# A change to a kernel

A Trainium2 kernel in raw Bass. Each change is traced through the code before it is run; then its result is given, and at the end why.

## The inputs

The reference program's inputs, by name, type and shape:

~~~text
L0_attn_x: float32 [2, 1024, 256]
L0_attn_weight_qkv: float32 [3072, 256]
L0_attn_weight_proj: float32 [256, 2048]
L0_ffn_SU_ug: float32 [256]
L0_ffn_SU_dp: float32 [1024]
L0_ffn_Wscale_ug: float32 [2048]
L0_ffn_Wscale_dp: float32 [256]
L0_ffn_W_up: float32 [1024, 256]
L0_ffn_W_gate: float32 [1024, 256]
L0_ffn_W_down: float32 [256, 1024]
L0_c: float32 [2, 256]
L0_wmod: float32 [256, 1536]
~~~

## The kernel

This version passes the check below. Parts that the changes do not touch are left out, as marked.

~~~python
import numpy as np
import concourse.bass as bass
from concourse import mybir
from contextlib import ExitStack
F32 = mybir.dt.float32
F32R = mybir.dt.float32r
ALU = mybir.AluOpType
ACT = mybir.ActivationFunctionType
AX = mybir.AxisListType
P = 128
B, SEQ, HID = 2, 1024, 256
NKV, QPG, D = 4, 4, 128
INTER = 1024
KH = HID // P
NT = SEQ // P
NM = INTER // P
CH = 512
CT = CH // P
NC_B = SEQ // CH
LP = 2
QB = 32
NQ = P // QB
WIDE = SEQ + P
WHOLE = 2
NP = NT // LP
GW = (QPG + 1) * D
GV = 2 * D
NV = NT // 2
SCALE = float(D) ** -0.5
EPS = 1e-5
MASKED = -1e30
TURNS = B * NKV
NW = NT // 2
WINDOWS = [(NT - 1 - p, p) for p in range(NW)]
HEAD = 3
UNITS = []
for big, small in WINDOWS:
    UNITS += [(big, j) for j in range(HEAD)] + [(small, j) for j in range(small + 1)] + [(big, j) for j in range(HEAD, big + 1)]
NU = len(UNITS)
LAST = {i: max(n for n, u in enumerate(UNITS) if u[0] == i) for i in range(NT)}
SCORED = [i for pair in WINDOWS for i in pair]
FINISHED = [i for big, small in WINDOWS for i in (small, big)]
SA, CA, GA, SB, CB, GB = range(6)
QS = [[("q", h, half) for h in range(QPG)] for half in range(2)]
VS = [("v", 0, n) for n in range(NV)]
CHUNKS_FIRST = [("k", 0, 0)] + QS[0] + [("k", 0, 1)] + QS[1] + VS
CHUNKS_EVEN = [("k", 0, 0), ("k", 0, 1)] + QS[1] + VS + QS[0]
CHUNKS_ODD = [("k", 0, 0), ("k", 0, 1)] + QS[1] + QS[0]
LAG = 2
def chunks(t):
    if t % 2:
        return CHUNKS_ODD
    return CHUNKS_EVEN if t else CHUNKS_FIRST
def window(i):
    return min(i, NT - 1 - i)
CHUNKS_AT = [(4, 4, 3, 3), (3, 3, 2, 2)]
def walk():
    def scores(t, i):
        return [(t, "S", i, h) for h in range(QPG)]
    s7 = scores(0, NT - 1)
    out = [(0, "C", 0, 0), (0, "C", 1, 0), (0, "L0", 0, 0), (0, "C", 2, 0), (0, "LH0", 0, 0), (0, "C", 3, 0), (0, "M", 0, 0)]
    out += [(0, "C", c, 0) for c in (4, 5, 6)] + [(0, "G", 0, 0), (0, "C", 7, 0), (0, "WM", 0, 0), (0, "WP", 0, 0)]
    out += [(0, "C", c, 0) for c in (8, 9, 10, 11)] + [s7[0], (0, "C", 12, 0), s7[1], (0, "C", 13, 0)] + s7[2:]
    for t in range(TURNS):
        s0, s6 = scores(t, 0), scores(t, NT - 2)
        rest = [(t - 1, "Y", i, 0) for i in WINDOWS[-1][::-1]] if t else []
        out += rest[:1] + [(t, "VS", 0, 0)] + s0[3 if t else 0:] + ([s6[0]] if t else []) + rest[1:]
        out += [(t, "WP", 0, 0)] if t else []
        behind, due = [], []
        def value():
            n = behind.pop(0)
            out.append((t, "V", n, 0))
            if due and due[0][0] == 1:
                out.append((t, "Y", due.pop(0)[1], 0))
            for row in due:
                row[0] -= 1
            if n == LAST[UNITS[n][0]]:
                due.append([3 if n >= NU - 3 else 2, UNITS[n][0]])
        for p, pair in enumerate(WINDOWS):
            units = [n for n, u in enumerate(UNITS) if u[0] in pair]
            fill = [[] for _ in units]
            if p + 1 < NW:
                for k, item in enumerate([item for i in WINDOWS[p + 1] for item in scores(t, i)][p == 0 and t > 0:]):
                    fill[k + (p == 0) * (1 if not t else (k > 1) + (k > 2))].append(item)
            elif t + 1 < TURNS:
                left = [(t + 1, "C", c, 0) for c in range(len(chunks(t + 1)))]
                for k, many in enumerate(CHUNKS_AT[(t + 1) % 2]):
                    fill[k] += left[:many]
                    del left[:many]
                for h, item in enumerate(scores(t + 1, NT - 1) + scores(t + 1, 0)[:1]):
                    fill[len(CHUNKS_AT[0]) + h].append(item)
                fill[1].append((t + 1, "WM", 0, 0))
            if p == 1:
                for k, what in ((0, "LF"), (3, "LN"), (5, "L"), (6, "LH"), (7, "LL")):
                    fill[k].append((t, what, 0, 0))
            if p == 2 and t + 1 < TURNS:
                fill[3].append((t, "W", 0, 0))
            if p == 3 and t == 1:
                for k in range(5):
                    fill[k + 3].append((t, "GB", k, 0))
            if t + 1 == TURNS and p > 1:
                fill[2].append((t, "B", p - 2, 0))
            if t + 1 == TURNS and p == 3:
                fill[5].append((t, "H", 0, 0))
            for n, extra in zip(units, fill):
                out += extra[:1] + [(t, "T", n, 0)] + extra[1:]
                behind.append(n)
                if len(behind) > LAG:
                    value()
        while behind:
            if len(behind) == LAG and t + 1 < TURNS:
                value()
                out += scores(t + 1, 0)[1:3]
            value()
        assert [i for _, i in due] == list(WINDOWS[-1][::-1])
    return out + [(TURNS - 1, "Y", i, 0) for i in WINDOWS[-1][::-1]]
WALK = walk()
TURNED = [(t, what, k) for t, what, n, _ in WALK for k in {"T": (n,), "L": (0,)}.get(what, ())]
PIECES = [0, 1, 4, 5, 2, 3]
FIRST = [("P", 0), ("P", 1), ("G", 0), ("P", 2), ("G", 1), ("D", 0), ("P", 3), ("G", 2), ("D", 1), ("P", 4), ("G", 3),
         ("D", 2), ("P", 5), ("G", 4), ("D", 3), ("L", 0), ("G", 5), ("D", 4), ("L", 1), ("G", 6), ("D", 5), ("L", 2),
         ("G", 7), ("L", 3), ("D", 6)]
def halves(i, h):
    n = i * P + (h + 1) * QB if i >= WHOLE else (i + 1) * P
    return (2, n // 2) if n > CH else (1, n)
def build(nc, x_in, wqkv, wv, wproj, wmod, c_cols, wug, wdn, su_ug, su_dp, ws_ug, ws_dp, ident_in, mask_in, had_in, out):
    ctx = ExitStack()
    with ctx:
        def sb(name, shape, dt=F32):
            return ctx.enter_context(nc.sbuf_tensor(name, shape, dt))
        def sem(name):
            return ctx.enter_context(nc.semaphore(name))
        x = sb("x", [P, B * NT, HID])
        h_hi = sb("h_hi", [P, KH, B * SEQ], F32R)
        h_lo = sb("h_lo", [P, KH, B * SEQ], F32R)
        q_hi = sb("q_hi", [P, QPG, SEQ], F32R)
        q_lo = sb("q_lo", [P, QPG, SEQ], F32R)
        k_hi = sb("k_hi", [P, SEQ], F32R)
        k_lo = sb("k_lo", [P, SEQ], F32R)
        v_hi = sb("v_hi", [P, NT, D], F32R)
        v_lo = sb("v_lo", [P, NT, D], F32R)
        prob = sb("prob", [P, 2, QPG, SEQ + P])
        pt_hi = sb("pt_hi", [P, 3, CH], F32R)
        pt_lo = sb("pt_lo", [P, 3, CH], F32R)
        o_hi = sb("o_hi", [P, 2, CH], F32R)
        o_lo = sb("o_lo", [P, 2, CH], F32R)
        wv_raw = sb("wv_raw", [P, KH, GV])
        w_raw = sb("w_raw", [P, KH, GW])
        w_hi = sb("w_hi", [P, KH, GW], F32R)
        w_lo = sb("w_lo", [P, KH, GW], F32R)
        wp_raw = sb("wp_raw", [P, QPG, HID])
        wp_hi = sb("wp_hi", [P, QPG, HID], F32R)
        wp_lo = sb("wp_lo", [P, QPG, HID], F32R)
        raw_down = sb("raw_down", [P, NM * HID])
        sum_dn, dif_dn = (sb(name, [P, 2, KH, HID])[:, :, :, :] for name in ("sum_down", "dif_down"))
        had_r = [sb(f"had_r{n}", [P, 2 * P], F32R)[:, :] for n in range(2)]
        ga_row = sb("ga_row", [P, B, HID])
        gb_row = sb("gb_row", [P, B, HID])
        ws_row = sb("ws_row", [P, HID])
        cols = sb("cols", [P, 6, KH, B])
        ident = sb("ident", [P, P])
        mask_f = sb("mask_f", [P, SEQ + P - QB])
        nmax = sb("nmax", [P, 4, QPG])
        rsum = sb("rsum", [P, 4, QPG])
        rinv = sb("rinv", [P, 4, QPG])
        xhat0 = sb("xhat", [P, LP, HID])
        h320 = sb("h32", [P, KH, LP * P])
# ... lines 168 to 179 left out
        def part(start, *shape):
            size = int(np.prod(shape))
            names = "abcd"[:len(shape)]
            return flat[:, start:start + size].rearrange(
                f"p ({' '.join(names)}) -> p {' '.join(names)}", **dict(zip(names, shape)))
        wv_split = sb("wv_split", [P, 2, KH, GV], F32R)
        wv_hi, wv_lo = wv_split[:, 0, :, :], wv_split[:, 1, :, :]
        v_raw = raw_down[:, :].rearrange("p (g j d) -> p g j d", g=2, j=NT)
        xhat = [xhat0, part(0, LP, HID)]
        h32 = [h320, part(512, KH, LP * P)]
# ... lines 190 to 195 left out
        g32, silu = (prob[:, 0, n * 2:n * 2 + 2, 0:CH] for n in range(2))
        scaled = prob[:, 1, 0, 0:SEQ].rearrange("p (t n) -> p t n", t=CT)
        o_out = prob[:, 1, 2, 0:SEQ].rearrange("p (t n) -> p t n", t=CT)
        raw_hi = [w_hi[:, :, 0:CH], o_hi[:, :, :]]
        raw_lo = [w_lo[:, :, 0:CH], o_lo[:, :, :]]
# ... lines 201 to 205 left out
        psum = [ctx.enter_context(nc.psum_tensor(f"ps{n}", [P, 2 * CH], F32)) for n in range(4)]
        S = [psum[0], psum[1]]
        T = [psum[2][:, 0:CH], psum[2][:, CH:2 * CH]]
        X = [psum[3][:, 0:CH], psum[3][:, CH:2 * CH]]
        O = [X[(window(i) + (i < CT)) % 2] for i in range(NT)]
        x_in_s = [sem(f"x_loaded{c}") for c in range(NC_B)] + [sem("x_loaded_rest")]
        x_first_s = [sem(f"x_first_loaded{g}") for g in range(2)]
        c_s, ident_s, small_s = sem("c_loaded"), sem("ident_loaded"), sem("small_loaded")
        wmod_s = [sem(f"wmod_loaded{n}") for n in range(2)]
        wraw_s = sem("w_raw_loaded")
        wpraw_s = sem("wp_raw_loaded")
        consts, mods_read = sem("constants_made"), sem("modulations_read")
        silu_e = sem("mod_exp")
        silu_c = sem("mod_silu")
        mod_mm = sem("mod_multiplied")
        mod_ok, gate_ok = sem("mod_ready"), sem("gate_ready")
        dve_self = sem("dve_self")
        zero_s = sem("later_keys_zero")
        pool_self = sem("pool_self")
        w_hi_s, wp_scaled, wp_hi_s = sem("w_hi_done"), sem("wp_scaled"), sem("wp_hi_done")
        w_first_s, w_key_s = sem("w_first_hi_done"), sem("w_key_ready")
        dve_gate, act_gate, pool_gate = sem("dve_gate"), sem("act_gate"), sem("pool_gate")
        ln = [{k: sem(f"ln{r}_{k}") for k in ("stats", "aggr", "vare", "rstd", "xhat", "tr", "h32", "hi", "lo")} for r in range(3)]
        LN_SLOTS = [2, 1, 1]
        qkv_done, qkv_hi, qkv_lo = sem("qkv_done"), sem("qkv_hi"), sem("qkv_lo")
        v_raw_s, v_hi_s, v_lo_s = sem("v_raw_done"), sem("v_hi_done"), sem("v_lo_done")
        wvraw_s, wv_hi_s, wv_ready = sem("wv_raw_loaded"), sem("wv_hi_done"), sem("wv_ready")
        s_done, max_done, exp_done = sem("scores_done"), sem("max_done"), sem("exp_done")
        rinv_done, prob_done = sem("rinv_done"), sem("prob_done")
        t_done, pth_done, ptl_done = sem("transposed"), sem("pt_hi_done"), sem("pt_lo_done")
        pv_done, oh_done, ol_done = sem("pv_done"), sem("o_hi_done"), sem("o_lo_done")
        y_done, add_done = sem("y_done"), sem("x_added")
        w_ready, wp_ready = sem("w_ready"), sem("wp_ready")
        raw_s = [sem(f"raw_loaded{n}") for n in range(5)]
        had_s, fly_s = sem("had_loaded"), sem("butterflies")
        rhi_s, rlo_s, fmm_s, fhi_s, wf_ok = (sem("raw_hi_done"), sem("raw_lo_done"), sem("hadamard_done"),
                                             sem("wf_hi"), sem("wf_ready"))
        rlo0_s, rhi1_s = sem("raw_lo_first_done"), sem("raw_hi_second_done")
        gu_s, silu_s, g32_s, ghi_s, g_ok = sem("gate_up_done"), sem("silu_done"), sem("g32_done"), sem("g_hi_done"), sem("g_ready")
        dn_s, scaled_s, fin_s, out_s = sem("down_done"), sem("down_scaled"), sem("out_ready"), [sem(f"out_stored{a}") for a in range(KH)]
        PER_PE = {qkv_done: 12, s_done: 32, t_done: NU, pv_done: NU, y_done: NT}
        PER_ACT = {qkv_hi: 10, v_raw_s: 2, v_hi_s: 2, exp_done: 32, pth_done: NU, oh_done: NT}
        PER_DVE = {qkv_lo: 10, v_lo_s: 2, max_done: 32, ptl_done: NU, ol_done: NT, add_done: NT}
        PER_POOL = {prob_done: 32, rinv_done: 32}
        per = {s.name: n for d in (PER_PE, PER_ACT, PER_DVE, PER_POOL) for s, n in d.items()}
        def this(s, t, k):
            return (t + 1) * per[s.name] + k
        def multiplied(t, c):
            return this(qkv_done, t, c) + t % 2 * 2
        def bank_number(t, c):
            return (c if t == 0 else c - len(chunks(t))) % 4
        def bank(t, c):
            if t == 0 and c >= 8:
                return X[c % 2]
            n = bank_number(t, c)
            return S[n // 2][:, n % 2 * CH:(n % 2 + 1) * CH]
        def nth(t, c):
            return len([x for x in chunks(t)[:c] if (x[0] == "v") == (chunks(t)[c][0] == "v")]) + 1
        def ring(t, what, n=0):
            return T[TURNED.index((t, what, n)) % 2]
        def ring_free(t, what, n=0):
            m = TURNED.index((t, what, n)) - 2
            if m < 0:
                return ln[0]["lo"], NP + LN_SLOTS[0]
            t, what, n = TURNED[m]
            if what == "T":
                return ptl_done, this(ptl_done, t, n + 1)
            return ln[1]["h32"], t + 2
        def evicted(t, c):
            s = v_raw_s if chunks(t)[c][0] == "v" else qkv_lo
            return s, this(s, t, nth(t, c))
        def scored(i, h):
            return SCORED.index(i) * QPG + h + 1
        def place(i):
            return window(i) % 2 * 2 + (i < CT)
        def row(i, h, start=0, stop=None):
            at = WIDE - (i + 1) * P if i >= CT else 0
            return prob[:, window(i) % 2, h, at + start:at + (halves(i, h)[0] * halves(i, h)[1] if stop is None else stop)]
        def query_rows(q):
            return q[:, :, :].rearrange("p h n -> p (h n)")
        def queries(q, i, h):
            return query_rows(q)[:, i * CH + h * P:i * CH + (h + 1) * P]
        def query_chunk(q, h, half):
            part = query_rows(q)[:, half * QPG * CH:(half + 1) * QPG * CH]
            return part.rearrange("p (b h q) -> p b h q", h=QPG, q=QB)[:, :, h, :]
        def by_squares(columns):
            return columns.rearrange("p (b q) -> p b q", q=QB)
        def head_order(columns):
            return columns.rearrange("p (a h q) -> p h a q", a=NQ, h=QPG)
        def by_head(columns):
            return columns.rearrange("p (h a q) -> p h a q", a=NQ, h=QPG)
        def out_slot(i):
            return FINISHED.index(i) % 2
        def score_banks(i, h):
            at = 0 if halves(i, h)[0] == 2 else h // 2 * CH
            return S[h % 2][:, at:at + halves(i, h)[0] * CH]
        def ln_step(r, b, g, slot):
            if r == 1:
                return b * NKV + g, b * -NT + g * LP + NT, b * -1 + 1, b
            n = g * LN_SLOTS[r] + slot
            return n, r // 2 * NT + n * LP, r // 2, r // 2
        W = [X if n == 1 else T for n in range(len(PIECES))]
        def g_slot(m):
            return 2 if m == NM - 1 else m % 2
        def ln_bank(r, b, g, slot):
            if r == 1:
                return ring(b * NKV + g, "L")
            return T[g % 2] if r == 2 else T[slot]
        block = ctx.enter_context(nc.Block())
        @block.sync
        def _(sp):
            for a in range(KH):
                sp.sem_inc(out_s[a], 16)
            def load_x(c):
                sp.dma_start(x[:, c * CT:(c + 1) * CT, :],
                             x_in[c * CT:(c + 1) * CT, :, :].rearrange("t p n -> p t n")).then_inc(x_in_s[min(c, NC_B)], 16)
            def load_wmod(n):
                part_n = slice((0, 2, 6)[n] * HID, (0, 2, 6)[n + 1] * HID)
                sp.dma_start(wmod_sb[:, :, part_n], wmod[:, part_n].rearrange("(k p) n -> p k n", p=P)).then_inc(wmod_s[n], 16)
# ... lines 325 to 335 left out
            for t in range(TURNS):
                sp.wait_ge(wp_ready, t + 1)
                sp.dma_start(wp_raw[:, :, :],
                             wproj[t % NKV, :, :].rearrange("p (h n) -> p h n", h=QPG)).then_inc(wpraw_s, 16)
                if t == 0:
                    load_x(2)
# ... lines 342 to 357 left out
            with sp.Fori(0, B * NC_B) as c:
                for a in range(KH):
                    sp.wait_ge(fin_s, c * KH + a + 1)
                    sp.dma_start(out[bass.ds(c * CT + 2 * a, 2), :, :].rearrange("t p n -> p t n"),
                                 o_out[:, 2 * a:2 * a + 2, :]).then_inc(out_s[a], 16)
            for a in range(KH):
                sp.wait_ge(out_s[a], 16 * (B * NC_B + 1))
        @block.gpsimd
        def _(pool):
# ... lines 367 to 372 left out
            def ln_rstd(r, b, g, slot):
                n = ln_step(r, b, g, slot)[0]
                pool.wait_ge(ln[r]["vare"], n + 1)
                g_.tensor_tensor(rstd[:, slot, :], vare[:, slot, :], mhalf[:, :], ALU.pow).then_inc(ln[r]["rstd"], 1)
            def ln_low(r, b, g, slot):
                n, block, _, _ = ln_step(r, b, g, slot)
                pool.wait_ge(ln[r]["hi"], n + LN_SLOTS[r] + 1)
                at = bass.ds(block * P, LP * P)
                g_.tensor_tensor(h_lo[:, :, at], h32[slot][:, :, :], h_hi[:, :, at].bitcast(F32), ALU.subtract).then_inc(ln[r]["lo"], 1)
            def split_w():
                g_.tensor_scalar(w_hi[:, :, :], w_raw[:, :, :], 1.0, 1.0, ALU.mult, ALU.mult).then_inc(w_hi_s, 1)
            def split_wv(t):
                pool.wait_ge(wvraw_s, (t // 2 + 1) * 16)
                if t:
                    pool.wait_ge(qkv_done, multiplied(t - 1, len(chunks(t - 1))))
                g_.tensor_scalar(wv_hi, wv_raw[:, :, :], 1.0, 1.0, ALU.mult, ALU.mult).then_inc(wv_hi_s, 1)
                pool.wait_ge(wv_hi_s, t // 2 + 1)
                g_.tensor_tensor(wv_lo, wv_raw[:, :, :], wv_hi.bitcast(F32), ALU.subtract).then_inc(wv_ready, 1)
# ... lines 391 to 398 left out
            def butterfly(stage):
                w = raw_dn
                if stage == 0:
                    pool.wait_ge(raw_s[4], 16)
                    g_.tensor_tensor(sum_dn, w[:, :, :, 0, :], w[:, :, :, 1, :], ALU.add)
                    g_.tensor_tensor(dif_dn, w[:, :, :, 0, :], w[:, :, :, 1, :], ALU.subtract).then_inc(fly_s, 1)
                else:
                    pool.wait_ge(fly_s, 1)
                    for one, z in enumerate((sum_dn, dif_dn)):
                        g_.tensor_tensor(w[:, 0, :, one, :], z[:, 0, :, :], z[:, 1, :, :], ALU.add)
                        last = g_.tensor_tensor(w[:, 1, :, one, :], z[:, 0, :, :], z[:, 1, :, :], ALU.subtract)
                    last.then_inc(fly_s, 1)
            def scale_wp(t):
                pool.wait_ge(gate_ok, 1)
                pool.wait_ge(wpraw_s, (t + 1) * 16)
                g_.tensor_tensor(wp_raw[:, :, :], wp_raw[:, :, :],
                                 ga_row[:, t // NKV:t // NKV + 1, :].to_broadcast([P, QPG, HID]), ALU.mult).then_inc(wp_scaled, 1)
            def split_wp(t):
                pool.wait_ge(y_done, this(y_done, t, 0))
                pool.wait_ge(wp_scaled, t + 1)
                pool.sem_inc(pool_gate, 1)
                g_.tensor_scalar(wp_hi[:, :, :], wp_raw[:, :, :], 1.0, 1.0, ALU.mult, ALU.mult).then_inc(wp_hi_s, 1)
                pool.wait_ge(wp_hi_s, t + 1)
                g_.tensor_tensor(wp_lo[:, :, :], wp_raw[:, :, :], wp_hi[:, :, :].bitcast(F32), ALU.subtract).then_inc(wp_ready, 1)
            def normalise(t, i, h):
                e = scored(i, h)
                at = place(i)
                pool.wait_ge(exp_done, this(exp_done, t, e))
                g_.tensor_tensor(rinv[:, at, h:h + 1], rsum[:, at, h:h + 1], mone[:, :], ALU.pow).then_inc(rinv_done, 1)
                pool.wait_ge(rinv_done, this(rinv_done, t, e))
                pool.sem_inc(pool_gate, 1)
                if WHOLE <= i < CT and h < NQ - 1:
                    g_.memset(prob[:, window(i) % 2, h, i * P + (h + 1) * QB:(i + 1) * P], 0.0)
                g_.tensor_scalar(row(i, h), row(i, h), rinv[:, at, h:h + 1], 1.0, ALU.mult, ALU.mult).then_inc(prob_done, 1)
            for t, what, n, h in WALK:
                if what == "G":
                    pool.wait_ge(mods_read, 1)
                    for h in range(NQ - 1):
                        last = g_.memset(prob[:, :, h, WIDE - P + (h + 1) * QB:WIDE], 0.0)
                    last.then_inc(zero_s, 1)
                if what == "LF":
                    ln_rstd(1, t // NKV, t % NKV, 0)
                if what == "S":
                    normalise(t, n, h)
                if what == "LL":
                    ln_low(1, t // NKV, t % NKV, 0)
                if what == "W":
                    pool.wait_ge(wraw_s, (t + 2) * 16)
                    pool.wait_ge(qkv_done, multiplied(t, len(chunks(t))))
                    split_w()
                    pool.wait_ge(w_hi_s, t + 1)
                    g_.tensor_tensor(w_lo[:, :, :], w_raw[:, :, :], w_hi[:, :, :].bitcast(F32),
                                     ALU.subtract).then_inc(w_ready, 1)
                    if t % 2:
                        split_wv(t + 1)
                if what == "M":
# ... lines 455 to 461 left out
            def raw_high(n):
                if n >= 2:
                    pool.wait_ge(fmm_s, (n - 1) * KH)
                g_.tensor_scalar(raw_hi[n % 2], raw[PIECES[n]], 1.0, 1.0, ALU.mult, ALU.mult).then_inc(rhi_s, 1)
# ... lines 466 to 480 left out
        def _(act):
            a_ = nc.scalar
            for s, n in PER_ACT.items():
                act.sem_inc(s, n)
            for r, slots in enumerate(LN_SLOTS):
# ... lines 486 to 488 left out
            act.wait_ge(c_s, 16)
            a_.activation(sc[:, 1, :, :], sc[:, 0, :, :], ACT.Exp, scale=-1.0).then_inc(silu_e, 1)
            act.dma_start(su_u[:, :], su_ug).then_inc(small_s, 16)
            act.dma_start(su_d[:, :], su_dp).then_inc(small_s, 16)
            act.dma_start(ws_u[:, :], ws_ug).then_inc(small_s, 16)
            act.dma_start(ws_row[:, :], ws_dp).then_inc(small_s, 16)
            def ln_modulate(r, b, g, slot):
                n, block, batch, which = ln_step(r, b, g, slot)
                shift, gain = SA + 3 * which, CA + 3 * which
                act.wait_ge(ln[r]["lo"], n + 1)
                act.wait_ge(ln[r]["tr"], n + LN_SLOTS[r] + 1)
                for k in range(KH):
                    last = a_.activation(h32[slot][:, k, :], ln_bank(r, b, g, slot)[:, k * LP * P:(k + 1) * LP * P], ACT.Identity,
                                         scale=cols[:, bass.ds(gain, 1), k, bass.ds(batch, 1)].rearrange("p a b -> p (a b)"),
                                         bias=cols[:, bass.ds(shift, 1), k, bass.ds(batch, 1)].rearrange("p a b -> p (a b)"))
                last.then_inc(ln[r]["h32"], 1)
            act.wait_ge(wraw_s, 16)
            a_.activation(w_hi[:, :, :], w_raw[:, :, :], ACT.Copy).then_inc(w_first_s, 1)
            act.wait_ge(mod_ok, 1)
            for slot in range(2):
                ln_modulate(0, 0, 0, slot)
            def v_high(t):
                act.wait_ge(v_raw_s, this(v_raw_s, t // 2 * 2, NV))
                act.wait_ge(pv_done, this(pv_done, t, 0))
                for n in range(2):
                    a_.activation(v_hi[:, 4 * n:4 * n + 4, :], v_raw[:, t % 2, 4 * n:4 * n + 4, :], ACT.Copy).then_inc(v_hi_s, 1)
            def chunk(t, c):
                what, h, half = chunks(t)[c]
                act.wait_ge(qkv_done, multiplied(t, c + 1))
                span = slice(half * CH, (half + 1) * CH)
                if what == "v":
                    if half == 0:
                        act.wait_ge(v_lo_s, this(v_lo_s, t, 0))
                    a_.activation(v_raw[:, :, 2 * half:2 * half + 2, :],
                                  bank(t, c).rearrange("p (j g d) -> p g j d", j=2, g=2), ACT.Copy).then_inc(v_raw_s, 1)
                elif what == "k":
                    a_.activation(k_hi[:, span], bank(t, c), ACT.Copy).then_inc(qkv_hi, 1)
                else:
                    a_.activation(query_chunk(q_hi, h, half), by_squares(bank(t, c)), ACT.Copy, scale=SCALE).then_inc(qkv_hi, 1)
            waiting = []
            def exps():
                while waiting:
                    t, i, h = waiting.pop(0)
                    nb, w = halves(i, h)
                    act.wait_ge(max_done, this(max_done, t, scored(i, h)))
                    a_.activation(row(i, h).rearrange("p (a n) -> p a n", a=nb),
                                  score_banks(i, h).rearrange("p (a n) -> p a n", a=nb)[:, :, 0:w],
                                  ACT.Exp, bias=nmax[:, place(i), h:h + 1], scale=-1.0,
                                  accum_out=rsum[:, place(i), h:h + 1]).then_inc(exp_done, 1)
            for t, what, n, h in WALK:
                if what == "C":
                    if t == 0:
                        exps()
                    chunk(t, n)
                    exps()
                if what == "L0":
                    for slot in range(2):
                        ln_modulate(0, 0, 1, slot)
                if what == "VS":
                    exps()
                    v_high(t)
                if what == "L":
                    exps()
                    ln_modulate(1, t // NKV, t % NKV, 0)
# ... lines 553 to 555 left out
                if what == "T":
                    act.wait_ge(t_done, this(t_done, t, n + 1))
                    a_.activation(pt_hi[:, n % 3, :], ring(t, "T", n), ACT.Copy).then_inc(pth_done, 1)
                    exps()
                if what == "V" and n == LAST[UNITS[n][0]]:
                    i = UNITS[n][0]
                    act.wait_ge(pv_done, this(pv_done, t, n + 1))
                    a_.activation(by_head(o_hi[:, out_slot(i), :]), head_order(O[i]), ACT.Copy).then_inc(oh_done, 1)
            act.wait_ge(small_s, 5 * 16)
            a_.activation(sc[:, 1, :, :], sc[:, 0, :, :], ACT.Silu)
            act.wait_ge(raw_s[1], 16)
            act.wait_ge(y_done, (TURNS + 1) * NT)
            a_.activation(raw_hi[1], raw[1], ACT.Copy).then_inc(rhi1_s, 1)
            def weights_high(n):
                piece = PIECES[n]
                for k in range(KH):
                    act.wait_ge(fmm_s, n * KH + k + 1)
                    if piece < 4:
                        a_.activation(wu_hi[:, k, piece * CH:(piece + 1) * CH], W[n][k], ACT.Identity,
                                      scale=su_u[:, k:k + 1]).then_inc(fhi_s, 1)
                    else:
                        for one in range(2):
                            m = 2 * (piece - 4) + one
                            last = a_.activation(wd_hi[k][:, m, :], W[n][k][:, one * HID:(one + 1) * HID],
                                                 ACT.Identity, scale=su_d[:, 4 * k + m:4 * k + m + 1])
                        last.then_inc(fhi_s, 1)
            def gate(c, m):
                act.wait_ge(g32_s, c * NM + m + 1)
                act.wait_ge(gu_s, c * NM + m + 1)
                a_.activation(silu[:, m % 2, :], S[m % 2][:, 0:CH], ACT.Silu,
                              scale=ws_u[:, NM + m:NM + m + 1]).then_inc(silu_s, 1)
            for what, n in FIRST:
                if what == "P":
# ... lines 589 to 597 left out
        def _(dve):
# ... lines 599 to 605 left out
            def link(ins):
                count[0] += 1
                ins.then_inc(dve_self, 1)
                dve.wait_ge(dve_self, count[0])
# ... lines 610 to 613 left out
            v_.tensor_copy(scb[:, :, :, :], sc[:, 1, :, :].unsqueeze(3).to_broadcast([P, KH, B, P])).then_inc(silu_c, 1)
            def guard(dst, tmp1, tmp2):
                link(v_.scalar_tensor_tensor(tmp1, dst, -1.0, dst, ALU.mult, ALU.max))
                link(v_.tensor_scalar(tmp1, tmp1, 0.25, None, ALU.max))
                link(v_.tensor_scalar(tmp2, dst, 0.0, 2.0, ALU.is_ge, ALU.mult))
                return v_.scalar_tensor_tensor(dst, tmp2, -1.0, tmp1, ALU.add, ALU.mult)
# ... lines 620 to 632 left out
            def ln_normalise(r, b, g, slot):
                s = ln[r]
                n, block, _, _ = ln_step(r, b, g, slot)
                dve.wait_ge(s["tr"], n + 1)
                dve.wait_ge(s["rstd"], n + 1)
                for j in range(LP):
                    last = v_.tensor_scalar(xhat[slot][:, j, :], x[:, bass.ds(block + j, 1), :].rearrange("p a n -> p (a n)"),
                                            mv[:, slot, j, 0:1], rstd[:, slot, j:j + 1], ALU.subtract, ALU.mult)
                last.then_inc(s["xhat"], 1)
            def ln_high(r, b, g, slot):
                n, block, _, _ = ln_step(r, b, g, slot)
                dve.wait_ge(ln[r]["h32"], n + LN_SLOTS[r] + 1)
                v_.tensor_copy(h_hi[:, :, block * P:(block + LP) * P], h32[slot][:, :, :]).then_inc(ln[r]["hi"], 1)
            def ln_low(r, b, g, slot):
                n, block, _, _ = ln_step(r, b, g, slot)
                dve.wait_ge(ln[r]["hi"], n + LN_SLOTS[r] + 1)
                at = slice(block * P, (block + LP) * P)
                v_.tensor_tensor(h_lo[:, :, at], h32[slot][:, :, :], h_hi[:, :, at].bitcast(F32), ALU.subtract).then_inc(ln[r]["lo"], 1)
# ... lines 651 to 672 left out
            def modulations():
                dve.wait_ge(mod_mm, 2)
                v_.tensor_copy(ga_row[:, :, :], X[0].rearrange("p (b n) -> p b n", b=B))
                v_.tensor_copy(gb_row[:, :, :], X[1].rearrange("p (b n) -> p b n", b=B))
                v_.tensor_copy(cols[:, SB:CB + 1, :, :],
                               T[1][:, SB * KH * B:(CB + 1) * KH * B].rearrange("p (v k b) -> p v k b", v=2, k=KH)).then_inc(mods_read, 1)
            def gates():
                dve.wait_ge(mods_read, 1)
                dve.wait_ge(small_s, 5 * 16)
                v_.tensor_scalar(cols[:, CB, :, :], cols[:, CB, :, :], 1.0, None, ALU.add).then_inc(mod_ok, 1)
                guard(ga_row[:, :, :], guard_a, guard_b).then_inc(gate_ok, 1)
            def gate_down(k):
                if k == 0:
                    link(v_.scalar_tensor_tensor(guard_a, gb_row[:, :, :], -1.0, gb_row[:, :, :], ALU.mult, ALU.max))
                if k == 1:
                    link(v_.tensor_scalar(guard_a, guard_a, 0.25, None, ALU.max))
                if k == 2:
                    link(v_.tensor_scalar(guard_b, gb_row[:, :, :], 0.0, 2.0, ALU.is_ge, ALU.mult))
                if k == 3:
                    link(v_.scalar_tensor_tensor(gb_row[:, :, :], guard_b, -1.0, guard_a, ALU.add, ALU.mult))
                if k == 4:
                    link(v_.tensor_tensor(gb_row[:, :, :], gb_row[:, :, :], ws_row[:, :].unsqueeze(1).to_broadcast([P, B, HID]),
                                          ALU.mult))
            def chunk(t, c):
                what, h, half = chunks(t)[c]
                span = slice(half * CH, (half + 1) * CH)
                dve.wait_ge(qkv_hi, this(qkv_hi, t, nth(t, c)))
                if what == "k":
                    v_.tensor_tensor(k_lo[:, span], bank(t, c), k_hi[:, span].bitcast(F32), ALU.subtract).then_inc(qkv_lo, 1)
                else:
                    v_.scalar_tensor_tensor(query_chunk(q_lo, h, half), by_squares(bank(t, c)), SCALE,
                                            query_chunk(q_hi, h, half).bitcast(F32), ALU.mult, ALU.subtract).then_inc(qkv_lo, 1)
            def v_low(t):
                for n in range(2):
                    dve.wait_ge(v_hi_s, this(v_hi_s, t, n + 1))
                    v_.tensor_tensor(v_lo[:, 4 * n:4 * n + 4, :], v_raw[:, t % 2, 4 * n:4 * n + 4, :],
                                     v_hi[:, 4 * n:4 * n + 4, :].bitcast(F32), ALU.subtract).then_inc(v_lo_s, 1)
            for t, what, n, h in WALK:
                if what == "C" and chunks(t)[n][0] != "v":
                    chunk(t, n)
                if what == "M":
# ... lines 714 to 717 left out
                        ln_low(0, 0, 1, slot)
                if what == "H":
                    dve.wait_ge(had_s, 16)
                    for a in range(2):
                        last = v_.tensor_copy(had_r[a], had_f[:, a, :])
                    last.then_inc(consts, 1)
                if what == "G":
                    gates()
                if what == "GB":
                    gate_down(n)
                if what == "VS":
                    v_low(t)
                if what == "LF":
                    dve.wait_ge(x_in_s[2], (B - 1) * NC_B * 16)
                    dve.wait_ge(add_done, this(add_done, t, 0))
                    ln_front(1, t // NKV, t % NKV, 0)
                if what == "LN":
                    ln_normalise(1, t // NKV, t % NKV, 0)
                if what == "LH":
                    ln_high(1, t // NKV, t % NKV, 0)
                if what == "S":
                    nb, w = halves(n, h)
                    dve.wait_ge(s_done, this(s_done, t, scored(n, h)))
                    scores = score_banks(n, h).rearrange("p (a n) -> p a n", a=nb)[:, :, 0:w]
                    stop = SEQ if n >= WHOLE else SEQ + P - (h + 1) * QB
                    late = mask_f[:, stop - nb * w:stop].rearrange("p (a n) -> p a n", a=nb)
                    v_.tensor_tensor_reduce(scores, scores, late, -1.0, 3.0e38, ALU.add, ALU.min,
                                            nmax[:, place(n), h:h + 1]).then_inc(max_done, 1)
                if what == "T":
                    dve.wait_ge(pth_done, this(pth_done, t, n + 1))
                    v_.tensor_tensor(pt_lo[:, n % 3, :], ring(t, "T", n), pt_hi[:, n % 3, :].bitcast(F32),
                                     ALU.subtract).then_inc(ptl_done, 1)
                if what == "V" and n == LAST[UNITS[n][0]]:
                    i = UNITS[n][0]
                    dve.wait_ge(oh_done, this(oh_done, t, FINISHED.index(i) + 1))
                    v_.tensor_tensor(by_head(o_lo[:, out_slot(i), :]), head_order(O[i]), by_head(o_hi[:, out_slot(i), :].bitcast(F32)),
                                     ALU.subtract).then_inc(ol_done, 1)
                if what == "Y":
                    dve.wait_ge(y_done, this(y_done, t, FINISHED.index(n) + 1))
                    tile = x[:, t // NKV * NT + n, :]
                    v_.tensor_tensor(tile, O[n][:, 0:HID], tile, ALU.add).then_inc(add_done, 1)
            def raw_low(n):
                if n == 1:
                    dve.wait_ge(rhi1_s, 1)
                else:
                    dve.wait_ge(rhi_s, n)
                v_.tensor_tensor(raw_lo[n % 2], raw[PIECES[n]], raw_hi[n % 2].bitcast(F32), ALU.subtract).then_inc(rlo_s, 1)
            def weights_low(n):
                piece = PIECES[n]
# ... lines 767 to 780 left out
            def gated(c, m):
                dve.wait_ge(silu_s, c * NM + m + 1)
                v_.scalar_tensor_tensor(g32[:, m % 2, :], S[m % 2][:, CH:2 * CH], ws_u[:, m:m + 1], silu[:, m % 2, :],
                                        ALU.mult, ALU.mult).then_inc(g32_s, 1)
                dve.wait_ge(g32_s, c * NM + m + 3)
                v_.tensor_copy(g_hi[:, g_slot(m), :], g32[:, m % 2, :]).then_inc(ghi_s, 1)
                dve.wait_ge(ghi_s, c * NM + m + 1)
                v_.tensor_tensor(g_lo[:, g_slot(m), :], g32[:, m % 2, :], g_hi[:, g_slot(m), :].bitcast(F32),
                                 ALU.subtract).then_inc(g_ok, 1)
            def scale_out(c):
                for a in range(KH):
                    dve.wait_ge(dn_s, c * KH + a + 1)
                    v_.tensor_tensor(scaled[:, 2 * a:2 * a + 2, :], X[a].rearrange("p (j n) -> p j n", j=2),
                                     gb_row[:, bass.ds(c // NC_B, 1), :].to_broadcast([P, 2, HID]), ALU.mult).then_inc(scaled_s, 1)
            def finish(c):
                for a in range(KH):
                    dve.wait_ge(scaled_s, (c + 1) * KH + a + 1)
                    dve.wait_ge(out_s[a], (c + 1) * 16)
                    v_.tensor_tensor(o_out[:, 2 * a:2 * a + 2, :], scaled[:, 2 * a:2 * a + 2, :],
                                     x[:, bass.ds(c * CT + 2 * a, 2), :], ALU.add).then_inc(fin_s, 1)
            for what, n in FIRST:
                if what == "P":
# ... lines 803 to 827 left out
        def _(pe):
            mm, tr = nc.tensor.matmul, nc.tensor.transpose
            for s, n in PER_PE.items():
                pe.sem_inc(s, n)
            def three(dst, w_h, w_l, r_h, r_l, start, stop):
                mm(dst, w_h, r_h, start=start, stop=False)
                mm(dst, w_h, r_l, start=False, stop=False)
                return mm(dst, w_l, r_h, start=False, stop=stop)
            for r, slots in enumerate(LN_SLOTS):
                pe.sem_inc(ln[r]["tr"], slots)
            def modulation(dst, v):
                for k in range(KH):
                    for a in range(KH):
                        last = mm(dst[:, k * B:(k + 1) * B], wmod_sb[:, a, v * HID + k * P:v * HID + (k + 1) * P],
                                  sc[:, 1, a, :], start=a == 0, stop=a == KH - 1)
                return last
            def ln_transpose(r, b, g, slot):
                n = ln_step(r, b, g, slot)[0]
                if r == 0:
                    pe.wait_ge(ln[r]["h32"], n + 1)
                elif r == 2 and n > 0:
                    pe.wait_ge(ln[r]["h32"], n)
                pe.wait_ge(ln[r]["xhat"], n + 1)
                for k in range(KH):
                    for j in range(LP):
                        last = tr(ln_bank(r, b, g, slot)[:, (k * LP + j) * P:(k * LP + j + 1) * P],
                                  xhat[slot][:, j, k * P:(k + 1) * P], ident[:, :])
                last.then_inc(ln[r]["tr"], 1)
# ... lines 856 to 863 left out
            def modulations():
                pe.wait_ge(wmod_s[1], 16)
                pe.wait_ge(ln[0]["h32"], LN_SLOTS[0] + NP)
                for v in (SB, CB):
                    modulation(T[1][:, v * KH * B:(v + 1) * KH * B], v)
                for v, dst in ((GA, X[0]), (GB, X[1])):
                    for b in range(B):
                        for a in range(KH):
                            last = mm(dst[:, b * HID:(b + 1) * HID], scb[:, a, b, :], wmod_sb[:, a, v * HID:(v + 1) * HID],
                                      start=a == 0, stop=a == KH - 1)
                last.then_inc(mod_mm, 1)
            def chunk(t, c):
                what, h, half = chunks(t)[c]
                if t == c == 0:
                    pe.wait_ge(w_key_s, 1)
                if c == (0 if t else 1):
                    pe.wait_ge(w_ready, t + 1)
                if t and c < 4:
                    pe.wait_ge(exp_done, this(exp_done, t - 1, scored(WINDOWS[-1][1], (0, 2, 1, 3)[bank_number(t, c)])))
                if c == 0 and t == NKV:
                    pe.wait_ge(ln[1]["lo"], LN_SLOTS[1] + NKV)
                if t == 0 and c in (0, 5):
                    pe.wait_ge(ln[0]["lo"], LN_SLOTS[0] + (4 if c else 2))
                if t == 0 and c in (8, 9):
                    pe.wait_ge(mods_read, 1)
                elif c >= 4:
                    pe.wait_ge(*evicted(t, c - (2 if t == 0 and c > 9 else 4)))
                if what == "v":
                    if half == 0:
                        pe.wait_ge(wv_ready, t // 2 + 1)
                    for j in range(2):
                        start = t // NKV * SEQ + (2 * half + j) * P
                        for k in range(KH):
                            last = three(bank(t, c)[:, j * GV:(j + 1) * GV], h_hi[:, k, start:start + P], h_lo[:, k, start:start + P],
                                         wv_hi[:, k, :], wv_lo[:, k, :], j == k == 0, j == 1 and k == KH - 1)
                    last.then_inc(qkv_done, 1)
                    return
                at = {"q": h, "k": QPG}[what] * D
                start = t // NKV * SEQ + half * CH
                for k in range(KH):
                    last = three(bank(t, c), w_hi[:, k, at:at + D], w_lo[:, k, at:at + D],
                                 h_hi[:, k, start:start + CH], h_lo[:, k, start:start + CH], k == 0, k == KH - 1)
                last.then_inc(qkv_done, 1)
            for t, what, n, h in WALK:
                if what == "C":
                    chunk(t, n)
                if what == "L0":
                    for slot in range(2):
                        ln_transpose(0, 0, 1, slot)
                if what == "M":
                    modulations()
                if what == "L":
                    pe.wait_ge(*ring_free(t, "L"))
                    ln_transpose(1, t // NKV, t % NKV, 0)
                if what == "S":
                    e = scored(n, h)
                    if e <= 2 and t:
                        last = len(chunks(t))
                        for c in (last - 4, last - 3) if e == 1 else (last - 2, last - 1):
                            pe.wait_ge(*evicted(t, c))
                    elif e <= QPG and not t:
                        pe.wait_ge(*evicted(t, 9))
                    if e > 2:
                        pe.wait_ge(exp_done, this(exp_done, t, e - 2 if n >= CT or h < 2 else e - 4))
                    nb, w = halves(n, h)
                    wide = max(w, 2 * P)
                    dst = score_banks(n, h)
                    for a in range(nb):
                        mm(dst[:, a * CH:a * CH + wide], queries(q_hi, n, h), k_hi[:, a * w:a * w + wide],
                           start=True, stop=False)
                    for a in range(nb):
                        mm(dst[:, a * CH:a * CH + wide], queries(q_hi, n, h), k_lo[:, a * w:a * w + wide],
                           start=False, stop=False)
                    for a in range(nb):
                        last = mm(dst[:, a * CH:a * CH + wide], queries(q_lo, n, h), k_hi[:, a * w:a * w + wide],
                                  start=False, stop=True)
                    last.then_inc(s_done, 1)
                if what == "T":
                    i, j = UNITS[n]
                    if t == n == 0:
                        pe.wait_ge(zero_s, 1)
                    pe.wait_ge(*ring_free(t, "T", n))
                    for q in range(QPG):
                        if j == 0:
                            pe.wait_ge(prob_done, this(prob_done, t, scored(i, q)))
                        last = tr(ring(t, "T", n)[:, q * P:(q + 1) * P], row(i, q, j * P, (j + 1) * P), ident[:, :])
                    last.then_inc(t_done, 1)
                if what == "V":
                    i, j = UNITS[n]
                    p = window(i)
                    if j == 0 and t == p == 0:
                        pe.wait_ge(*evicted(t, len(chunks(t)) - (2 if i >= CT else 1)))
                    elif j == 0 and i >= CT:
                        pe.wait_ge(add_done, this(add_done, t, 2 * p - 1))
                    elif j == 0:
                        pe.wait_ge(add_done, this(add_done, t, 2 * p))
                    if n == 0:
                        pe.wait_ge(v_lo_s, this(v_lo_s, t, 1))
                    if i == NT - 1 and j == CT:
                        pe.wait_ge(v_lo_s, this(v_lo_s, t, 2))
                    pe.wait_ge(ptl_done, this(ptl_done, t, n + 1))
                    three(O[i], v_hi[:, j, :], v_lo[:, j, :], pt_hi[:, n % 3, :], pt_lo[:, n % 3, :],
                          j == 0, j == i).then_inc(pv_done, 1)
                if what == "Y":
# ... lines 968 to 970 left out
                    pe.wait_ge(ol_done, this(ol_done, t, f))
                    for q in range(QPG):
                        at = slice(q * P, (q + 1) * P)
                        last = three(O[n][:, 0:HID], o_hi[:, out_slot(n), at], o_lo[:, out_slot(n), at],
                                     wp_hi[:, q, :], wp_lo[:, q, :], q == 0, q == QPG - 1)
                    last.then_inc(y_done, 1)
            def weights(n):
                if n == 0:
                    pe.wait_ge(ptl_done, (TURNS + 1) * NU)
                    pe.wait_ge(consts, 1)
                    pe.wait_ge(rlo0_s, 1)
# ... lines 982 to 987 left out
                for k in range(KH):
                    for src in (0, 1):
                        mat = minus if k and src else plus
                        mm(W[n][k], mat, raw_hi[n % 2][:, src, :], start=not src, stop=False)
                        last = mm(W[n][k], mat, raw_lo[n % 2][:, src, :], start=False, stop=bool(src))
                    last.then_inc(fmm_s, 1)
            def gate_up(c, m):
                pe.wait_ge(g32_s, c * NM + m + 1)
                at = m // 2 * CH + m % 2 * P
                for a in (0, 1):
                    for k in range(KH):
                        col = at + (0 if a else 2 * P)
                        last = three(S[m % 2][:, a * CH:(a + 1) * CH], wu_hi[:, k, col:col + P], wu_lo[:, k, col:col + P],
                                     h_hi[:, k, bass.ds(c * CH, CH)], h_lo[:, k, bass.ds(c * CH, CH)],
                                     k == 0, k == KH - 1)
                last.then_inc(gu_s, 1)
            def down(c, m):
                if m == 0:
                    pe.wait_ge(scaled_s, (c + 1) * KH)
                pe.wait_ge(g_ok, c * NM + m + 1)
                for tile in range(CT):
                    at = slice(tile * P, (tile + 1) * P)
                    last = three(X[tile // 2][:, tile % 2 * HID:(tile % 2 + 1) * HID],
                                 g_hi[:, g_slot(m), at], g_lo[:, g_slot(m), at],
                                 wd_hi[m // 4][:, m % 4, :], wd_lo[m // 4][:, m % 4, :], m == 0 and tile % 2 == 0, m == NM - 1 and tile % 2 == 1)
                    if m == NM - 1 and tile % 2:
                        last.then_inc(dn_s, 1)
# ... lines 1015 to 1042 left out
def kernel(**inputs):
    import concourse.bacc as bacc
    from concourse.bass_utils import run_bass_kernel_spmd
    def get(name):
        return np.asarray(inputs[name])
# ... lines 1048 to 1073 left out
    for name, a in arrays.items():
        a = np.ascontiguousarray(a)
        feed[f"in_{name}"] = a
        args.append(nc.dram_tensor(f"in_{name}", a.shape, mybir.dt.from_np(a.dtype), kind="ExternalInput").ap())
    args.append(nc.dram_tensor("out_y", (B * NT, P, HID), F32, kind="ExternalOutput").ap())
# ... lines 1079 to 1082 left out
~~~

## The check

Each version is built for the chip and then run in the instruction-level simulator with its race detector on. The run must end, and the outputs must be finite and agree with the reference within bounds. A version can fail by a data race, a semaphore race, a deadlock, NaN or inf, wrong values, a read of memory that it has not written, or a refusal by the build. The simulator fills memory that was never written with NaN and refuses most reads of bytes that still belong to an earlier tile.

## Change 1, to the kernel above

~~~diff
--- before.py
+++ after.py
@@ -21,7 +21,7 @@
 QB = 32
 NQ = P // QB
 WIDE = SEQ + P
-WHOLE = 2
+WHOLE = 1
 NP = NT // LP
 GW = (QPG + 1) * D
 GV = 2 * D
@@ -121,7 +121,7 @@
          ("D", 2), ("P", 5), ("G", 4), ("D", 3), ("L", 0), ("G", 5), ("D", 4), ("L", 1), ("G", 6), ("D", 5), ("L", 2),
          ("G", 7), ("L", 3), ("D", 6)]
 def halves(i, h):
-    n = i * P + (h + 1) * QB if i >= WHOLE else (i + 1) * P
+    n = i * P + (h + 1) * QB if i != WHOLE else (i + 1) * P
     return (2, n // 2) if n > CH else (1, n)
 def build(nc, x_in, wqkv, wv, wproj, wmod, c_cols, wug, wdn, su_ug, su_dp, ws_ug, ws_dp, ident_in, mask_in, had_in, out):
     ctx = ExitStack()
@@ -135,6 +135,8 @@
         h_lo = sb("h_lo", [P, KH, B * SEQ], F32R)
         q_hi = sb("q_hi", [P, QPG, SEQ], F32R)
         q_lo = sb("q_lo", [P, QPG, SEQ], F32R)
+        q_first = sb("q_first", [P, NQ, QPG, QB])
+        k_first = sb("k_first", [P, P])
         k_hi = sb("k_hi", [P, SEQ], F32R)
         k_lo = sb("k_lo", [P, SEQ], F32R)
         v_hi = sb("v_hi", [P, NT, D], F32R)
@@ -228,6 +230,7 @@
         ln = [{k: sem(f"ln{r}_{k}") for k in ("stats", "aggr", "vare", "rstd", "xhat", "tr", "h32", "hi", "lo")} for r in range(3)]
         LN_SLOTS = [2, 1, 1]
         qkv_done, qkv_hi, qkv_lo = sem("qkv_done"), sem("qkv_hi"), sem("qkv_lo")
+        first_s = sem("first_row_done")
         v_raw_s, v_hi_s, v_lo_s = sem("v_raw_done"), sem("v_hi_done"), sem("v_lo_done")
         wvraw_s, wv_hi_s, wv_ready = sem("wv_raw_loaded"), sem("wv_hi_done"), sem("wv_ready")
         s_done, max_done, exp_done = sem("scores_done"), sem("max_done"), sem("exp_done")
@@ -244,7 +247,7 @@
         gu_s, silu_s, g32_s, ghi_s, g_ok = sem("gate_up_done"), sem("silu_done"), sem("g32_done"), sem("g_hi_done"), sem("g_ready")
         dn_s, scaled_s, fin_s, out_s = sem("down_done"), sem("down_scaled"), sem("out_ready"), [sem(f"out_stored{a}") for a in range(KH)]
         PER_PE = {qkv_done: 12, s_done: 32, t_done: NU, pv_done: NU, y_done: NT}
-        PER_ACT = {qkv_hi: 10, v_raw_s: 2, v_hi_s: 2, exp_done: 32, pth_done: NU, oh_done: NT}
+        PER_ACT = {qkv_hi: 10, first_s: 1 + QPG, v_raw_s: 2, v_hi_s: 2, exp_done: 32, pth_done: NU, oh_done: NT}
         PER_DVE = {qkv_lo: 10, v_lo_s: 2, max_done: 32, ptl_done: NU, ol_done: NT, add_done: NT}
         PER_POOL = {prob_done: 32, rinv_done: 32}
         per = {s.name: n for d in (PER_PE, PER_ACT, PER_DVE, PER_POOL) for s, n in d.items()}
@@ -427,7 +430,7 @@
                 g_.tensor_tensor(rinv[:, at, h:h + 1], rsum[:, at, h:h + 1], mone[:, :], ALU.pow).then_inc(rinv_done, 1)
                 pool.wait_ge(rinv_done, this(rinv_done, t, e))
                 pool.sem_inc(pool_gate, 1)
-                if WHOLE <= i < CT and h < NQ - 1:
+                if i != WHOLE and i < CT and h < NQ - 1:
                     g_.memset(prob[:, window(i) % 2, h, i * P + (h + 1) * QB:(i + 1) * P], 0.0)
                 g_.tensor_scalar(row(i, h), row(i, h), rinv[:, at, h:h + 1], 1.0, ALU.mult, ALU.mult).then_inc(prob_done, 1)
             for t, what, n, h in WALK:
@@ -522,8 +525,12 @@
                     a_.activation(v_raw[:, :, 2 * half:2 * half + 2, :],
                                   bank(t, c).rearrange("p (j g d) -> p g j d", j=2, g=2), ACT.Copy).then_inc(v_raw_s, 1)
                 elif what == "k":
+                    if half == 0:
+                        a_.activation(k_first[:, :], bank(t, c)[:, 0:P], ACT.Copy).then_inc(first_s, 1)
                     a_.activation(k_hi[:, span], bank(t, c), ACT.Copy).then_inc(qkv_hi, 1)
                 else:
+                    if half == 0:
+                        a_.activation(q_first[:, :, h, :], by_squares(bank(t, c)[:, 0:P]), ACT.Copy, scale=SCALE).then_inc(first_s, 1)
                     a_.activation(query_chunk(q_hi, h, half), by_squares(bank(t, c)), ACT.Copy, scale=SCALE).then_inc(qkv_hi, 1)
             waiting = []
             def exps():
@@ -739,7 +746,7 @@
                     nb, w = halves(n, h)
                     dve.wait_ge(s_done, this(s_done, t, scored(n, h)))
                     scores = score_banks(n, h).rearrange("p (a n) -> p a n", a=nb)[:, :, 0:w]
-                    stop = SEQ if n >= WHOLE else SEQ + P - (h + 1) * QB
+                    stop = SEQ if n != WHOLE else SEQ + P - (h + 1) * QB
                     late = mask_f[:, stop - nb * w:stop].rearrange("p (a n) -> p a n", a=nb)
                     v_.tensor_tensor_reduce(scores, scores, late, -1.0, 3.0e38, ALU.add, ALU.min,
                                             nmax[:, place(n), h:h + 1]).then_inc(max_done, 1)
@@ -928,6 +935,11 @@
                     nb, w = halves(n, h)
                     wide = max(w, 2 * P)
                     dst = score_banks(n, h)
+                    if n == 0:
+                        pe.wait_ge(first_s, this(first_s, t, 1 + QPG))
+                        mm(dst[:, 0:w], q_first[:, h, :, :].rearrange("p h q -> p (h q)"), k_first[:, 0:w],
+                           start=True, stop=True).then_inc(s_done, 1)
+                        continue
                     for a in range(nb):
                         mm(dst[:, a * CH:a * CH + wide], queries(q_hi, n, h), k_hi[:, a * w:a * w + wide],
                            start=True, stop=False)
~~~

### Trace

**Step 1. The diff, in order.**
- `WHOLE` goes from 2 to 1, and `halves` tests `i != WHOLE` instead of `i >= WHOLE`. This affects tile 0 score widths, `row` and `w`.
- New SBUF `q_first` [128,4,4,32] fp32 and `k_first` [128,128] fp32.
- New semaphore `first_s`, with 5 per turn in `PER_ACT`.
- The Pool memset in `normalise` uses the new test.
- ACT `chunk` gets extra copies out of `bank(t, c)[:, 0:P]` for half 0 of k and q, each adding 1 to `first_s`.
- The DVE mask `stop` uses the new test.
- The PE "S" item for tile 0 becomes one fp32 matmul plus `continue`.

**Step 2. Which tiles change shape?** For i = 1, the old code had 1 < 2, giving n = 256. The new code has i == WHOLE, giving n = 256 again. For i ≥ 2, n = i·128 + (h+1)·32 both times. For i = 0, n was 128 and is now 32, 64, 96, 128 for h = 0..3. Each is at most 512, so one bank, and `score_banks(0,h)` stays at `S[h%2]`, offset `h//2*CH`. Only tile 0 changes.

**Step 3. Is the mask aligned for tile 0?** `stop = SEQ`, so h = 0 takes `mask_f[:, 992:1024]`, h = 1 takes 960:1024 and h = 3 takes 896:1024. The diagonal 32-block therefore ends at column 1024. Tile 7 with h = 0 has n = 928 and also ends at 1024, so its last 32 columns are the same block. Tile 1 has stop = 1152-(h+1)·32 and starts 256 earlier. At h = 0 that is 864:1120, and its key block 128:160 falls on mask columns 992:1024. Both agree with one mask, whose contents are filled outside the printed lines.

**Step 4. Are the operands laid out the same?** `queries(q_hi, 0, h)` takes columns h·128..h·128+127 of a (b, head, q) layout: query block h, all heads, 32 queries each. ACT writes `q_first[:, :, h, :]`, where h is the head, from `by_squares(bank[:, 0:P])` = [P,4,32], scaled by SCALE. PE reads `q_first[:, h, :, :]`, where h is the block, giving [P, QPG·QB] = 128 contiguous columns ordered head, q. The order is identical. Half 0 columns 0:128 are sequence positions 0..127, and `k_first` likewise holds keys 0..127. Values match, in full fp32 instead of three split products.

**Step 5. Is the matmul legal?** Stationary is fp32 128×128, moving is fp32 128×w with w from 32 to 128, and output is fp32 in one bank. `start=True` overwrites exactly 0:w. DVE reads 0:w and writes 0:w, and ACT reads 0:w. Nothing past w is read from PSUM. Dropping `wide` exposes no unwritten column.

**Step 6. `first_s` counts.** The loop over `PER_ACT` adds 5 at start. In turn 0, k half 0 adds 1 and four q half 0 copies add 4, making 10. PE waits `this(first_s, 0, 5)` = 10. Turn 3 waits 4·5+5 = 25, and increments reach 5+4·5 = 25. `CHUNKS_EVEN` and `CHUNKS_ODD` each hold k half 0 once and QS[0] once, so the count holds every turn. Only ACT increments it. All C items of turn t precede (t, "S", 0, h) in the walk, in turn 0 and in later ones, so the wait has no cycle.

**Step 7. Could a later turn overwrite `k_first` or `q_first` while PE still reads them?** Tile 0 scores of turn t+1 sit at three places: the first in window 3's fill, two in the drain, and h = 3 at the head of turn t+1. The next k chunk is (t+2, "C", 0), in window 3 of turn t+1. ACT copies after `qkv_done`, raised by a later PE matmul. The Trainium skill's tensor-engine page says matmuls start and complete in program order, so the reads are over. The same holds for turn 0 against turn 1.

**Step 8. PSUM around the added ACT reads.** ACT first waits `qkv_done`. DVE touches the bank only after `qkv_hi`, which is raised by the second ACT copy. ACT is strict FIFO, so the first copy precedes it. PE reuses the bank after `evicted`, i.e. `qkv_lo`. ACT and DVE do not collide there. The two ACT copies write different buffers, with no read-after-write between them.

**Step 9. Do skipped lines matter at the `continue`?** It comes after the `e > 2` wait. Tile 0 has e = 5..8: h = 0 waits for exp 3, h = 1 for 4, h = 2 for 3, h = 3 for 4. Exps 3 and 4 are tile 7's last users of S[0] and S[1], so all four banks are free. h = 2 writes the other bank from h = 0. `s_done` still gets one increment. The remaining branches of that iteration concern other `what` values.

**Step 10. Does the transpose of tile 0 read unwritten or stale columns?** Transpose (0,0) reads `row(0, q, 0, 128)` = prob parity 0, columns 0:128. Pool writes 0:w and, for h < 3, memsets (h+1)·32:128: h = 0 gives 32:128, h = 2 gives 96:128. h = 3 has w = 128. All 128 columns are covered. The memset precedes the `tensor_scalar` carrying `prob_done` on the same cores and partitions, and each Q7 core goes through its share in order. The ranges are disjoint, so cores need nothing from each other.

**Step 11. Is the new memset ordered after the slot's old readers?** The previous user of parity 0, columns 0:384, is tile 2 of turn t-1. Its transposes sit in window 2, ahead of (t, "S", 0, 0) in window 3. The chain is transpose, then s_done on PE, then `max_done`, `exp_done` and Pool. Tile 7 occupies 128:1152 in the same parity, so the memset stays clear of it. Tile 2's next exp follows scores issued in window 1, after T of (0,0) in window 0. In turn 0, early views that might lie in prob are ordered by the same chain plus Pool's `mods_read` wait.

**Step 12. Do other scores lose a needed wait?** Tile 0 no longer reads q_hi, q_lo, k_hi or k_lo. Tile 7 in turn 0 waits for `evicted(0, 9)`, covering k and all q. In later turns e = 1 and e = 2 wait for the last four chunks. Those waits stand before tiles 6 and 1.

**Step 13. Space.** Growth is 2048 + 512 = 2560 bytes per partition. Printed buffers before the change:
- x, h_hi, h_lo, q_hi, q_lo: 81920.
- k and v: 16384.
- prob: 36864.
- pt and o: 20480.
- wv_raw and w: 17408.
- wp: 12288.
- raw_down, sum, dif: 16384.
- had_r: 2048.
- rows: 5120.
- cols, ident, mask: 5088.
- statistics: 192.
- xhat, h32: 4096.
- wv_split: 4096.

The sum is 222368, and 224928 after the change. Against 229376 active bytes this leaves 4448 for lines 168 to 179. The earlier sum already exceeds 208 KiB, so the passing build cannot be reserving the full 16 KiB scratch. The hidden allocations are unseen, so the total cannot be formed. This remains an open risk.

**Step 14. Weighing.** No ordering, counting, masking or coverage fault follows from the printed lines. The riskiest new access is the tile 0 transpose over columns that exp no longer writes. It is closed by the memset before `prob_done` in `normalise`. What remains is the SBUF margin, which would show as a refusal by the build. The forecast is a pass.

Verdict before the run: it passes the check (chance of passing: 84 in 100).

### Result

The version passed the check. It also gave the right result on a Trainium2 chip.

## Why change 1 passed

A near version failed with a data race:

~~~text
PsumBankConflict: PSUM bank conflict (core 0): DVE READ(ps0) and the earlier Activation READ(ps0) both use PSUM bank 0, partitions 0-31, and nothing orders them: the earlier instruction is Activation instruction #13 and engine DVE is only synchronized with Activation instructions through #12.
Prior Instruction I-1750 : ACT Activation out=[dt.float32@k_first_set:[[128, 128], [1, 128]]] in=[dt.float32@ps0_set:[[1024, 128], [1, 128]], 0, 1, 0] func=ActivationFunctionType.Copy  update:S[first_row_done]++1
[cut]
~~~

From that version to this one:

~~~diff
--- before.py
+++ after.py
@@ -526,11 +526,11 @@
                                   bank(t, c).rearrange("p (j g d) -> p g j d", j=2, g=2), ACT.Copy).then_inc(v_raw_s, 1)
                 elif what == "k":
-                    a_.activation(k_hi[:, span], bank(t, c), ACT.Copy).then_inc(qkv_hi, 1)
                     if half == 0:
                         a_.activation(k_first[:, :], bank(t, c)[:, 0:P], ACT.Copy).then_inc(first_s, 1)
+                    a_.activation(k_hi[:, span], bank(t, c), ACT.Copy).then_inc(qkv_hi, 1)
                 else:
-                    a_.activation(query_chunk(q_hi, h, half), by_squares(bank(t, c)), ACT.Copy, scale=SCALE).then_inc(qkv_hi, 1)
                     if half == 0:
                         a_.activation(q_first[:, :, h, :], by_squares(bank(t, c)[:, 0:P]), ACT.Copy, scale=SCALE).then_inc(first_s, 1)
+                    a_.activation(query_chunk(q_hi, h, half), by_squares(bank(t, c)), ACT.Copy, scale=SCALE).then_inc(qkv_hi, 1)
             waiting = []
             def exps():
~~~

The most fragile point is the extra ACT read of a chunk's PSUM bank. In `chunk`, the `k_first` and `q_first` copies stand before the copy that does `.then_inc(qkv_hi, 1)`. DVE enters the bank only after `dve.wait_ge(qkv_hi, this(qkv_hi, t, nth(t, c)))`. The ScalarE queue is strict FIFO, so that count also covers the earlier copy.

The near version put the extra copy after the increment. Its message names ACT `I-1750`, Activation instruction #13, writing `k_first` from `ps0`, against a DVE read of bank 0. DVE was synchronized only through #12. `first_s` does not help, because only PE waits on it. The DVE read is likely the `k_lo` subtraction, as the message does not name its output. The `q_first` copies had the same order in that version (not run past the first error).

The deciding rule is that two engines may not access one bank and quadrant at once, reads against reads included. The PSUM page and the message both state it. In the kernel before the change, ACT made one read per k or q chunk, and that read carried `qkv_hi`.

The other new risk closes too. Exp fills only `0:w` of tile 0's row, and the `memset` before `prob_done` clears the rest up to column 128.

The trace in hindsight. The forecast was right. Step 8 decided it: DVE touches the bank "only after `qkv_hi`, which is raised by the second ACT copy". That is exactly the order the near version lacked. Step 14 ranked the tile 0 transpose as riskiest, and step 10 closes that access. The counts hold on recount: `first_s` 10 in turn 0 and 25 in turn 3, exps 3, 4, 3, 4, and the printed SBUF sum of 222368 rising to 224928 bytes. The result settles the open space doubt of step 13, since the version built, and the unseen mask contents of step 3, since the values agreed. The remark in step 11 about early views in `prob` rested on left-out lines.

To carry over. When a second ACT read of a PSUM bank is added beside one whose increment hands the bank to DVE, check that the new read is issued before the instruction carrying that increment. A separate semaphore that only PE waits on does not by itself order DVE.
